# A change to a kernel

A Trainium2 kernel in raw Bass. Each change is traced through the code before it is run; then its result is given, and at the end why.

## The inputs

From the reference program:

~~~python
kernel_name = 'mk_metaformer_d4_conv_nhwc256_r4_f9f41d'
~~~

The reference program's inputs, by name, type and shape:

~~~text
x: float32 [2, 16, 16, 64]
L0_conv_in_proj_w: float32 [64, 256]
L0_conv_conv_w: float32 [128, 128, 3, 3]
L0_conv_conv_b: float32 [128]
L0_conv_xproj_w: float32 [192, 128]
L0_conv_dt_w: float32 [4, 128, 16]
L0_conv_dt_b: float32 [4, 128]
L0_conv_A_logs: float32 [4, 128, 16]
L0_conv_Ds: float32 [4, 128]
L0_conv_out_proj_w: float32 [128, 64]
L0_ffn_Wr: float32 [64, 8]
L0_ffn_br: float32 [8]
L0_ffn_ln_g: float32 [8, 64]
L0_ffn_ln_b: float32 [8, 64]
L0_ffn_W1: float32 [8, 64, 256]
L0_ffn_b1: float32 [8, 256]
L0_ffn_W2: float32 [8, 256, 64]
L0_ffn_b2: float32 [8, 64]
L1_conv_qkv_w: float32 [192, 64]
L1_conv_qkv_b: float32 [192]
L1_conv_proj_w: float32 [64, 64]
L1_conv_proj_b: float32 [64]
L1_conv_rpb: float32 [8, 13, 13]
L1_ffn_Wg: float32 [64, 8]
L1_ffn_bg: float32 [8]
L1_ffn_W1: float32 [8, 64, 256]
L1_ffn_b1: float32 [8, 256]
L1_ffn_W2: float32 [8, 256, 64]
L1_ffn_b2: float32 [8, 64]
L2_conv_W1: float32 [64, 16]
L2_conv_b1: float32 [16]
L2_conv_W2: float32 [16, 36]
L2_conv_b2: float32 [36]
L2_ffn_gate_w: float32 [64, 8]
L2_ffn_gate_b: float32 [8]
L2_ffn_w1: float32 [8, 64, 256]
L2_ffn_b1: float32 [8, 256]
L2_ffn_w2: float32 [8, 256, 64]
L2_ffn_b2: float32 [8, 64]
L3_conv_W: float32 [64, 64]
L3_ffn_gate_w: float32 [64, 16]
L3_ffn_gate_b: float32 [16]
L3_ffn_w1: float32 [16, 64, 128]
L3_ffn_w2: float32 [16, 64, 128]
L3_ffn_w3: float32 [16, 128, 64]
~~~

## The kernel

This version passes the check below. Parts that the changes do not touch are left out, as marked.

~~~python
from contextlib import ExitStack
import concourse.bass as bass
from concourse import mybir
import numpy as np
ALU = mybir.AluOpType
ACT = mybir.ActivationFunctionType
F32 = mybir.dt.float32
BF16 = mybir.dt.bfloat16
X_AXIS = mybir.AxisListType.X
P = 128
BATCH, SIDE, CH = 2, 16, 64
TOKENS = BATCH * SIDE * SIDE
TB = TOKENS // P
HALVES = P // CH
BANK = 512
IMAGES, HALF, TPI = BATCH, TOKENS // BATCH, TOKENS // BATCH // P
BIG = 1.0e30
FLT_MAX = 3.4028234663852886e38
INNER, STATE, RANK, DIRS = 128, 16, 16, 4
TILE_CH = P // STATE
GROUPS = 4
PER_GROUP = 32 // TILE_CH
SEQ = SIDE * SIDE
PAIRS_PER_DIR = GROUPS * PER_GROUP // 2
PAIRS = DIRS * PAIRS_PER_DIR
HC_SLOTS = 4
PAD = SIDE + 2
HEADS, HEAD_CH, WIN = 8, 8, 7
KEY_ROWS = 11
KEYS = KEY_ROWS * SIDE
KEY_HALF = KEYS // 2
# ... lines 32 to 38 left out
E_OF = [8, 8, 8, 16]
LN_OF_FFN = [1, 3, 5, 7]
EPS = [1e-6, 1e-5, 1e-6, 1e-5, 1e-6, 1e-5, 1e-6, 1e-5]
NORMS = [(n, im) for n in range(1, 6) for im in range(IMAGES)] + [(6, 0), (7, 0), (6, 1), (7, 1)]
RING = 8
# ... lines 44 to 54 stand in the diff
    ctx = ExitStack()
    with ctx:
        def sb(name, shape, dt=F32):
            return ctx.enter_context(nc.sbuf_tensor(name, shape, dt))
        def sem(name):
            return ctx.enter_context(nc.semaphore(name))
        ps = ctx.enter_context(nc.psum_tensor("ps", [P, 8, BANK], F32))
        def bank(i):
            return ps[:, i, :]
        def decay_banks(i):
            return ps[:, 2 * (i % 2):2 * (i % 2) + 2, :]
        def input_bank(i):
            return 6 if i == 1 else 4
# ... lines 68 to 78 stand in the diff
            return v[:, HALF * im:HALF * im + HALF]
        def of_image(im):
            return range(TPI * im, TPI * im + TPI)
# ... lines 82 to 93 left out
        state_sum = k32("state_sum").rearrange("p (m c) -> p m c", c=32)
# ... lines 95 to 99 left out
        def col(name, i=0):
            o = COLS_AT[name][0] + i
            return cols[:, o:o + 1]
        def colv(name):
            o, n = COLS_AT[name]
            return cols[:, o:o + n]
# ... lines 106 to 110 left out
        xt = sb("xt", [P, TOKENS])
        stats = sb("stats", [P, TB, 6])
        mv = sb("mv", [P, TB, 2])
        ve = sb("ve", [P, 2, TB])
        rstd = sb("rstd", [P, 2, TB])
        sq = sb("sq", [P, TB])
# ... lines 117 to 120 left out
        aneg = sb("aneg", [P, 64])
        w_out = sb("w_out", [P, CH])
        idle = sb("idle", [P, 512], BF16)
        wr = [sb(f"wr_{f}", [P, E_OF[f]]) for f in range(4)]
        b1f = sb("b1f", [P, 16])
# ... lines 126 to 131 left out
        w_pt = sb("w_pt", [P, CH])
        arena = sb("arena", [P, ARENA])
# ... lines 134 to 140 stand in the diff
        xp = view(18944 + 2048, 2 * PAD * PAD).rearrange("p (b h w) -> p b h w", b=2, h=PAD)
        states = [view(o, 1024).rearrange("p (s l) -> p s l", s=2) for o in (25088, 26112, 31232, 32256, 15616, 16640)]
        copied = [view(o, 1024).rearrange("p (s l) -> p s l", s=2) for o in (7168, 8192)]
        w_in = view(27136, 2 * INNER)
        w_conv = view(27392, TAPS * INNER).rearrange("p (s c) -> p s c", s=TAPS)
        w_xdt = view(28544, DIRS * P)[0:RANK].rearrange("p (k c) -> p k c", k=DIRS)
        w_dt = view(29056, DIRS * P)[0:RANK].rearrange("p (k c) -> p k c", k=DIRS)
        w_fdt = view(29568, DIRS * P).rearrange("p (k c) -> p k c", k=DIRS)
# ... lines 149 to 155 stand in the diff
        four = [view(6144 + 512 * q, 512) for q in range(4)]
        gate = view(9728, 1024).rearrange("p (r l) -> p r l", r=2)
        w1 = [sb("w1_0", [P, 8 * P])[:], view(11264, 1024), view(12288, 1024), view(13312, 2048)]
        w2 = [sb("w2_0", [P, 16, CH])[:]] + [view(19456 + 1024 * f, 1024).rearrange("p (b c) -> p b c", c=CH) for f in range(3)]
        qf = view(0, 1024).rearrange("p (a l) -> p a l", a=2)
        kf = view(1024, 1024).rearrange("p (a l) -> p a l", a=2)
# ... lines 162 to 171 stand in the diff
        ex = sb("ex", [P, 64]); ww = sb("ww", [P, 64]); wr1 = sb("wr1", [P, 64]); wr2 = sb("wr2", [P, 64])
# ... lines 173 to 180 left out
        spread_var, unscale_ready, half_ready = sem("spread_var"), sem("unscale_ready"), sem("half_ready")
        var_ready, rstd_ready, ln_ready = sem("var_ready"), sem("rstd_ready"), sem("ln_ready")
        xt_padded, w_i2_padded = sem("xt_padded"), sem("w_i2_padded")
        xt_ps, resid = [sem("xt_ps_0"), sem("xt_ps_1")], sem("resid")
        xt_sb = [sem("xt_sb_act"), sem("xt_sb_dve")]
        zeroed = sem("zeroed")
# ... lines 187 to 193 stand in the diff
        b1f_ready, hc_last = sem("b1f_ready"), sem("hc_last")
        bc_ps, bc_sb, diag_ready = sem("bc_ps"), sem("bc_sb"), sem("diag_ready")
        first_cols_zero, bias_half = sem("first_cols_zero"), sem("bias_half")
        dspread, uspread, exp_done = sem("dspread"), sem("uspread"), sem("exp_done")
        mul_done, scan_done, hc_done, sum_done = sem("mul_done"), sem("scan_done"), sem("hc_done"), sem("sum_done")
        gated_ready, proj_ps = sem("gated_ready"), sem("proj_ps")
# ... lines 200 to 203 left out
        logits_read = sem("logits_read")
        oh_ready, count_ps = sem("oh_ready"), sem("count_ps")
        pool_mul, copied_ps, copied_sb = sem("pool_mul"), sem("copied_ps"), sem("copied_sb")
# ... lines 207 to 219 left out
        def probs_copy(eng, u):
# ... lines 221 to 223 left out
            src, dst = bank(5 + u % 2)[0:KEY_HALF], pt[:, u % 4]
            if u % 2 == 0:
                eng.activation(dst, src, ACT.Copy).then_inc(pt_sb[0], 1)
# ... lines 227 to 232 stand in the diff
            return v.rearrange("p (h w) -> p h w", h=SIDE)
        def grid(v):
            return v.rearrange("p (b h w) -> p b h w", b=2, h=SIDE)
        def delta_u(eng, k):
            if k == 2:
                eng.wait_ge(u_ready, 1)
            elif k:
# ... lines 240 to 246 stand in the diff
                sp.dma_start(dst, src).then_inc(load[name], 16)
# ... lines 248 to 284 left out
        def _(pool):
            def norm_scale(n, im):
                tt = slice(TPI * im, TPI * im + TPI)
                pool.wait_ge(var_ready, norm_no(n, im) + 1)
                pool.tensor_tensor(rstd[:, 0, tt], ve[:, 0, tt], mhalf[:, 0, tt], ALU.pow).then_inc(rstd_ready, 1)
            def unscaled(im):
                tt = slice(TPI * im, TPI * im + TPI)
                pool.wait_ge(spread_var, im + 1)
                pool.tensor_tensor(unscale[:, tt], ve[:, 1, tt], mhalf[:, 1, tt], ALU.pow).then_inc(unscale_ready, 1)
            pool.memset(mhalf[:, 0], -0.5).then_inc(pool_step, 1)
            pool.memset(idle[:], 0.0).then_inc(pool_step, 1)
            pool.memset(xt[:], 0.0).then_inc(xt_padded, 1)
            pool.memset(xp, 0.0).then_inc(zeroed, 1)
            pool.memset(mhalf[:, 1], 0.5).then_inc(half_ready, 1)
            pool.wait_ge(pool_step, 1)
# ... lines 300 to 313 stand in the diff
                if i == 0:
                    pool.wait_ge(bc_sb, 2)
                elif i % PAIRS_PER_DIR == 0:
                    pool.wait_ge(bc_sb, 2 * k + 2)
# ... lines 318 to 340 stand in the diff
                pool.wait_ge(inverse, v + 1)
                w = pr[:, 4 * (v % 4):4 * (v % 4) + 4]
                pool.tensor_tensor(w, w, spread_last(rrec[:, 4 * v:4 * v + 4], KEYS), ALU.mult).then_inc(normed, 1)
# ... lines 344 to 355 left out
        def _(act):
            act.wait_ge(xt_padded, 1)
            def turned(n):
                m = P if n % 2 else CH
                act.wait_ge(xt_ps[0], n + 1)
                act.activation(xt[0:m, 0:HALF], turn_bank(n, 0)[0:m, 0:HALF], ACT.Copy).then_inc(xt_sb[0], 1)
# ... lines 362 to 364 left out
            act.activation(aexp[:], bank(4)[:, 0:64], ACT.Exp).then_inc(aexp_ready, 1)
# ... lines 366 to 371 stand in the diff
            act.preload_act_table_set("softplus")
            for k in range(DIRS):
                act.wait_ge(dts_ps, k + 1)
                act.activation(dd[:, k, 0], bank(k), ACT.Softplus, bias=col("dt_b", k)).then_inc(delta_ready, 1)
# ... lines 376 to 379 left out
            def input_copy(turn):
                n, s = divmod(turn, 2)
                act.wait_ge(copied_ps, turn + 1)
                if n >= 2:
                    act.wait_ge(pool_mul, n - 1)
                act.activation(copied[n % 2][:, s], bank(7), ACT.Copy).then_inc(copied_sb, 1)
            def decays(i):
# ... lines 387 to 392 stand in the diff
                    a = decay_banks(i)[:, s].rearrange("p (b l) -> p b l", b=2)[:, :, 1:SEQ]
                    act.activation(a, a, ACT.Exp, scale=aneg[:, q:q + 1]).then_inc(exp_done, 1)
            decays(0)
            bc_copy(1)
            for i in range(1, PAIRS):
# ... lines 398 to 402 left out
                if i == 2:
                    act.wait_ge(u_back_ready, 1)
                    act.activation(grid(u[:, 3]), columns_first(u[:, 1]), ACT.Copy).then_inc(u_back_ready, 1)
                if k < DIRS - 1 and ii in (4, 6):
# ... lines 407 to 412 stand in the diff
                for j in range(16):
# ... lines 414 to 428 left out
            def second_gate(f, im):
                act.wait_ge(gap, IMAGES * f + im + 1)
                if f != 2:
                    tt = slice(TPI * im, TPI * im + TPI)
                    act.activation(th[:, tt], m2[:, tt], ACT.Tanh, scale=-0.5).then_inc(gap_act, 1)
# ... lines 434 to 449 stand in the diff
            act.preload_act_table(ACT.Exp)
# ... lines 451 to 512 left out
        def _(pe):
            def keep_warm(n, into=5):
                for _ in range(n):
                    pe.matmul(bank(into), idle[:, 0:P], idle[:], start=True, stop=True)
            def turn(n, im):
                m = P if n % 2 else CH
                for t in of_image(im):
                    pe.wait_ge(ln_ready, t + 1 if n == 0 else TPI * norm_no(n, im) + TPI + t % TPI + 1)
                    last = pe.transpose(turn_bank(n, im)[0:m, (t % TPI) * P:(t % TPI + 1) * P], xn[:, t, 0:m], ident)
                last.then_inc(xt_ps[im], 1)
            def turned(n, im):
                pe.wait_ge(xt_sb[im], n + 1)
            def got(*names):
                for n in names:
                    pe.wait_ge(load[n], 16)
# ... lines 528 to 532 left out
            def folded_delta(k):
                return pe.matmul(bank(5)[:, k * P:(k + 1) * P], w_xdt[:, k], w_dt[:, k], start=True, stop=True)
            got("alog")
# ... lines 536 to 549 stand in the diff
                dy, dx = divmod(s, 3)
# ... lines 551 to 559 stand in the diff
                if q > 1:
# ... lines 561 to 566 left out
            def direct_input():
                pe.wait_ge(diag_ready, 1)
                for a in range(2):
                    pe.matmul(bank(6), d_mix[:, a], u[:, 2 * a], start=(a == 0), stop=False, skip_group_check=True)
# ... lines 571 to 576 stand in the diff
            bc_mm(0)
            def w1_block(f, blk):
                p, q = divmod(blk, 4)
                half, o = (q // 2, (2 * p + q % 2) * P) if f < 3 else (blk // 16, blk % 16 * P)
                return w1[f][CH * half:CH * half + CH, o:o + P]
            def bias_blocks(n):
# ... lines 583 to 586 left out
                half = n // 4
# ... lines 588 to 598 left out
            def delta_known(i, v):
                k, first = divmod(i, PAIRS_PER_DIR)
                if first == 0 and v == 0:
                    pe.wait_ge(delta_ready, k + 1)
# ... lines 603 to 614 stand in the diff
                last.then_inc(uspread, 1)
# ... lines 616 to 627 left out
            def spread_to_copy(turn):
                n, s = divmod(turn, 2)
                j = ON_POOL[n]
                k = j // PAIRS_PER_DIR
# ... lines 632 to 637 stand in the diff
            def sum_states(q):
# ... lines 639 to 656 stand in the diff
            spread_delta(0)
            spread_input(1)
            pe.wait_ge(bc_sb, 1)
            spread_input(0)
# ... lines 661 to 677 stand in the diff
                if i in TURNS:
                    spread_to_copy(TURNS.index(i))
# ... lines 680 to 698 stand in the diff
                    last = pe.matmul(logits_bank(f, im)[:, (t % TPI) * n:(t % TPI + 1) * n], xt[:, t * P:(t + 1) * P], wr[f][:],
                                     start=True, stop=True)
                last.then_inc(logits, 1)
            def hidden(f, im, p):
                base = 16 * (IMAGES * f + im)
                for j in (4 * p, 4 * p + 2):
                    if j >= 4:
                        pe.wait_ge(hid_ready, base + j - 2)
                    blk = 4 * p + (j % 4) // 2
                    pe.matmul(bank(1 + j % 4)[:, 0:HALF], w1_block(f, blk), img(xt[0:CH], im), start=True, stop=True)\
                      .then_inc(hid_ps, 1)
                    pe.matmul(bank(2 + j % 4)[:, 0:HALF], w1_block(f, blk + 2), img(xt[CH:P], im), start=True, stop=True)\
                      .then_inc(hid_ps, 1)
            def down(f, im, p):
                stage = IMAGES * f + im
                base = 16 * stage
                if p >= 2:
                    pe.wait_ge(yb_dve if p % 2 else yb_act, 2 * stage + p // 2)
                for q in range(4):
                    j = 4 * p + q
                    pe.wait_ge(hid_ready, base + j + 1)
                    o = CH * (q % 2)
                    last = pe.matmul(ps[o:o + CH, 5 + p % 2, 0:HALF], w2[f][:, 4 * p + 2 * (q % 2) + q // 2], hid[:, j],
                                     start=(q < 2), stop=(q >= 2), skip_group_check=True)
                last.then_inc(y_ready, 1)
            def output_turn(f, im, p):
                stage = IMAGES * f + im
                pe.wait_ge(yb_dve if p % 2 else yb_act, 2 * stage + p // 2 + 1)
                if p == 0:
                    pe.wait_ge(logits_read, stage + 1)
                    if f == 2:
                        pe.wait_ge(count_read, im + 1)
                if p < 3 and 3 * stage + p:
                    pe.wait_ge(comb, 3 * stage + p)
                for t in range(TPI):
                    last = pe.transpose(bank(7 if p < 3 else 0)[:, t * P:(t + 1) * P], yb[:, p, t * P:(t + 1) * P], ident)
                last.then_inc(y_turned, 1)
# ... lines 736 to 744 left out
            def experts(f, im, ahead):
# ... lines 746 to 757 stand in the diff
                    attention_out(1)
# ... lines 759 to 843 left out
            def values_of_four(v):
# ... lines 845 to 849 left out
                for w in range(TPI):
                    for kb in range(2):
                        for n in range(2):
                            for i, h in enumerate(pair(v + n)[1]):
                                o, c = 32 * (h % 4), HALF * (h // 4) + P * w
                                last = pe.matmul(ps[o:o + 32, 7, c:c + P], vz[:, 2 * (TPI * im + w) + kb, h],
# ... lines 856 to 862 stand in the diff
            scores(0)
            scores(1)
            pe.wait_ge(comb, 3 * IMAGES)
# ... lines 866 to 1001 left out
        def _(dve):
# ... lines 1003 to 1006 left out
            def settle():
                dve.wait_ge(dve_step, steps[0])
            def link(ins):
                mark(ins)
                settle()
            def norm(n, im):
                src = x[:, n]
                tt = slice(TPI * im, TPI * im + TPI)
                dve.wait_ge(resid, norm_no(n, im))
                for t in of_image(im):
                    mark(dve.bn_stats(stats[:, t], src[:, t]))
                settle()
                for t in of_image(im):
                    mark(dve.bn_aggr(mv[:, t], stats[:, t]))
                settle()
                if n == 1:
                    dve.tensor_scalar(ve[:, 0, tt], mv[:, tt, 1], 1.0 + EPS[1], EPS[1] * EPS[1], ALU.mult, ALU.add).then_inc(var_ready, 1)
                else:
                    dve.tensor_scalar(ve[:, 0, tt], mv[:, tt, 1], EPS[n], None, ALU.add).then_inc(var_ready, 1)
            def normed_rows(n, im):
                tt = slice(TPI * im, TPI * im + TPI)
                dve.wait_ge(rstd_ready, norm_no(n, im) + 1)
                for t in of_image(im):
                    w = 2 if n % 2 else 1
                    last = dve.tensor_scalar(xn[:, t, 0:w * CH].rearrange("p (w c) -> p w c", c=CH),
# ... lines 1032 to 1042 stand in the diff
                dve.tensor_copy(xt[0:m, HALF:], turn_bank(n, 1)[0:m, 0:HALF]).then_inc(xt_sb[1], 1)
            dve.wait_ge(load["x"], 16)
# ... lines 1045 to 1055 left out
            turned(0)
            dve.wait_ge(zeroed, 1)
# ... lines 1058 to 1065 stand in the diff
                mark(dve.tensor_scalar(d_mix[:, a], ident, col("ds", 2 * a), None, ALU.mult))
            settle()
            for a in range(2):
# ... lines 1069 to 1081 stand in the diff
            dve.wait_ge(delta_ready, DIRS)
            zero_first_columns(1)
            dve.wait_ge(bc_ps, 1)
            dve.tensor_copy(bc[:, 0, 0], bank(5)).then_inc(bc_sb, 1)
            def times_b(i):
# ... lines 1087 to 1133 stand in the diff
                ee = slice(n * im, n * im + n)
                stage = IMAGES * f + im
                dve.wait_ge(load["rows"], 16)
                dve.wait_ge(logits, stage + 1)
                from_pe = logits_bank(f, im)[:, 0:n]
                if f == 0:
# ... lines 1140 to 1142 left out
                    dve.wait_ge(logits_read, stage + 1)
                    link(dve.tensor_tensor(lg[:, ee], lg[:, ee], row(f"br_{f}")[:, 0:n], ALU.add))
                else:
                    dve.tensor_tensor(lg[:, ee], from_pe, row(f"br_{f}")[:, 0:n], ALU.add).then_inc(logits_read, 1)
# ... lines 1147 to 1152 stand in the diff
                if f == 2:
                    dve.tensor_tensor(tiles(oh16[:, ee], TPI), tiles(c1[:, ee], TPI), spread_last(i1[:, tt], e_n), ALU.is_equal)\
# ... lines 1155 to 1158 left out
                else:
# ... lines 1160 to 1165 stand in the diff
                tt = slice(TPI * im, TPI * im + TPI)
                ee = slice(n * im, n * im + n)
                stage = IMAGES * f + im
# ... lines 1169 to 1201 left out
            def weigh(f, im, src, e, out_, first, end, done):
                n, e_n = LN_OF_FFN[f], E_OF[f]
                for t in range(TPI):
                    in0 = src[:, t]
                    w = ww[:, n_weight(f, im, t, e):n_weight(f, im, t, e) + 1]
                    if not first:
                        dve.wait_ge(*added[t])
                        ins = dve.scalar_tensor_tensor(out=out_[:, t], in0=in0, scalar=w, in1=out_[:, t], op0=ALU.mult, op1=ALU.add)
                    elif f == 2:
                        ins = dve.tensor_scalar(out_[:, t], in0, w, None, ALU.mult)
                    else:
                        ins = dve.scalar_tensor_tensor(out=out_[:, t], in0=in0, scalar=w, in1=x[:, n, TPI * im + t],
# ... lines 1214 to 1253 left out
            def experts(f, im):
# ... lines 1255 to 1262 left out
                else:
                    norm(n + 1, 0)
# ... lines 1265 to 1270 stand in the diff
                if im == 0:
# ... lines 1272 to 1314 left out
            def attended(im):
                tt = slice(TPI * im, TPI * im + TPI)
                dve.wait_ge(apr_ps, im + 1)
# ... lines 1318 to 1325 stand in the diff
            masked_scores(0)
# ... lines 1327 to 1486 left out
        for half, tap in enumerate(taps):
# ... lines 1488 to 1518 left out
    w_in = a["L0_conv_in_proj_w"]
# ... lines 1520 to 1522 left out
    half = xproj.shape[0] // 2
# ... lines 1524 to 1566 left out
    of = np.where(rows < 0, 0, rows // (TAPS * CH // INV_GROUPS) * TAPS + rows % TAPS)
# ... lines 1568 to 1596 left out
~~~

## The check

Each version is built for the chip and then run in the instruction-level simulator with its race detector on. The run must end, and the outputs must be finite and agree with the reference within bounds. A version can fail by a data race, a semaphore race, a deadlock, NaN or inf, wrong values, a read of memory that it has not written, or a refusal by the build. The simulator fills memory that was never written with NaN and refuses most reads of bytes that still belong to an earlier tile.

## Change 1, to the kernel above

~~~diff
--- before.py
+++ after.py
@@ -44,11 +44,17 @@
 HC_ON_DVE = 1
 WARM_NORM = 17
 STATE_SLOTS = 6
-BIAS_AT = [23, 24, 25, 28, 29, 30, 31, 31]
+BIAS_AT = [23, 24, 24, 25, 25, 26, 26, 27]
+WHOLE = PAIRS - PAIRS_PER_DIR
+UNITS_PER_IMAGE = PAIRS_PER_DIR // IMAGES
 COPIED_AT = [(1, 2), (4, 6), (9, 10), (12, 14), (17, 18), (20, 22)]
 ON_POOL = [last + 5 for _, last in COPIED_AT]
 TURNS = [turn for both in COPIED_AT for turn in both]
 BC_AT = [PAIRS_PER_DIR * k + ii for k in range(DIRS - 1) for ii in (3, 5)]
+def image_of(i):
+    return (i - WHOLE) // UNITS_PER_IMAGE if i >= WHOLE else None
+def tiles_done(i):
+    return 2 * min(i, WHOLE) + 4 * max(i - WHOLE, 0)
 def products_by_dve(i):
     return sum(p not in ON_POOL for p in range(i + 1))
 def build(nc, d, out):
@@ -68,11 +74,15 @@
         def turn_bank(n, im):
             if n == 0:
                 return bank(im)
+            if (n, im) == (1, 0):
+                return bank(7)
             if (n, im) in ((4, 1), (5, 0)):
                 return bank(7)
             if (n, im) == (7, 0):
                 return bank(3)
             return bank(0)
+        def gated_bank(im):
+            return bank(0) if im else bank(7)
         def logits_bank(f, im):
             return bank(7) if (f, im) in ((0, 0), (2, 0), (3, 0)) else bank(0)
         def img(v, im):
@@ -134,7 +144,8 @@
         def view(at, n):
             return arena[:, at:at + n]
         u = view(0, 2048).rearrange("p (k l) -> p k l", k=DIRS)
-        zs = view(2048, 512)
+        zs = sb("zs", [P, TOKENS])[:]
+        gated = sb("gated", [P, TOKENS])[:]
         dd = view(2560, 4096).rearrange("p (k v l) -> p k v l", k=DIRS, v=2)
         spread = view(6656, PER_GROUP * P).rearrange("p (m c) -> p m c", c=P)
         bc = view(18944, 4096).rearrange("p (k v l) -> p k v l", k=DIRS, v=2)
@@ -149,7 +160,6 @@
         d_mix = view(15360, 2 * P).rearrange("p (k c) -> p k c", k=2)
         alog = view(30592, P)[0:64]
         hc = view(27136, HC_SLOTS * 1024).rearrange("p (b s l) -> p b s l", b=HC_SLOTS, s=2)
-        gated = view(2560, 512)
         hid = view(0, 16 * HALF).rearrange("p (r l) -> p r l", l=HALF)
         yb = view(4096, 8 * HALF).rearrange("p (q l) -> p q l", l=HALF)
         y_sum = view(10752, 128).rearrange("p (t c) -> p t c", c=CH)
@@ -162,10 +172,12 @@
         sm = view(5120, 16 * KEYS).rearrange("p (r k) -> p r k", r=16)
         pr = view(7936, 16 * KEYS).rearrange("p (r k) -> p r k", r=16)
         pt = view(23688, 4 * 512)[0:KEY_HALF].rearrange("p (r l) -> p r l", r=4)
-        vz = view(26248, 2048)[0:KEY_HALF].rearrange("p (u h c) -> p u h c", u=8, h=HEADS)
+        vz_all = sb("vz_all", [P, 2048])
+        vz = vz_all[0:KEY_HALF].rearrange("p (u h c) -> p u h c", u=8, h=HEADS)
         at = view(28296, 1024).rearrange("p (i l) -> p i l", i=2)
-        xpp = view(22528, 2 * PAD * PAD).rearrange("p (b h w) -> p b h w", b=2, h=PAD)
-        ih = view(23176, 512)
+        xpp_all = sb("xpp_all", [P, 2 * PAD * PAD])
+        xpp = xpp_all[:].rearrange("p (b h w) -> p b h w", b=2, h=PAD)
+        ih = sb("ih", [P, 512])[:]
         prod = view(23688, 5 * 512).rearrange("p (r l) -> p r l", r=5)
         lg = sb("lg", [P, 64]); dl = sb("dl", [P, 64]); c1 = sb("c1", [P, 64]); oh1 = sb("oh1", [P, 64])
         d2 = sb("d2", [P, 64]); g2 = sb("g2", [P, 64]); c2 = sb("c2", [P, 64]); oh2 = sb("oh2", [P, 64])
@@ -187,7 +199,7 @@
         prep_ps, fdt_ps, aexp_ready, aneg_ready = sem("prep_ps"), sem("fdt_ps"), sem("aexp_ready"), sem("aneg_ready")
         fdt_sb, bias_seen, w1_scaled = sem("fdt_sb"), sem("bias_seen"), sem("w1_scaled")
         xi_ps, z_ps, xp_ready, conv_ps, u0_ready = sem("xi_ps"), sem("z_ps"), sem("xp_ready"), sem("conv_ps"), sem("u0_ready")
-        zs_ready, z_read = sem("zs_ready"), sem("z_read")
+        zs_ready = sem("zs_ready")
         rev_ps, u_ready, dts_ps, delta_ready = sem("rev_ps"), sem("u_ready"), sem("dts_ps"), sem("delta_ready")
         delta_u_ready = [sem(f"delta_u_{k}") for k in range(DIRS)]
         u_back_ready = sem("u_back_ready")
@@ -227,6 +239,19 @@
             else:
                 eng.tensor_copy(dst, src).then_inc(pt_sb[1], 1)
         pt_sb = [sem("pt_sb_act"), sem("pt_sb_dve")]
+        def segments(v):
+            return v.rearrange("p s (j l) -> p (s j) l", l=SEQ)
+        def states_of(i):
+            h = states[i % STATE_SLOTS]
+            return h if i < WHOLE else segments(h)
+        def hc_of(i):
+            h = hc[:, i % HC_SLOTS]
+            return h if i < WHOLE else segments(h)
+        def token_row(i, v):
+            k = i // PAIRS_PER_DIR
+            if i < WHOLE:
+                return bc[:, k, v].unsqueeze(1).to_broadcast([P, 2, 2 * SEQ])
+            return img(bc[:, k, v], image_of(i)).unsqueeze(1).to_broadcast([P, 4, SEQ])
         def columns_first(v):
             return v.rearrange("p (b h w) -> p b w h", b=2, h=SIDE)
         def square_of(v):
@@ -240,7 +265,9 @@
                 eng.wait_ge(u_back_ready, 1 + k // 2)
             eng.wait_ge(delta_ready, k + 1)
             eng.tensor_tensor(dd[:, k, 1], dd[:, k, 0], u[:, k], ALU.mult).then_inc(delta_u_ready[k], 1)
-        pair_tiles = [[(2 * (i % 2) + s, (i % PAIRS_PER_DIR) // 2) for s in range(2)] for i in range(PAIRS)]
+        pair_tiles = [[(2 * (i % 2) + s, (i % PAIRS_PER_DIR) // 2) for s in range(2)] for i in range(WHOLE)]
+        four_tiles = [[[(2 * (i % 2) + s, 2 * ((i % UNITS_PER_IMAGE) // 2) + j) for s in range(2)] for j in range(2)]
+                      for i in range(PAIRS)]
         @block.sync
         def _(sp):
             def get(name, dst, src):
@@ -300,14 +327,18 @@
             pool.wait_ge(var_ready, 1)
             pool.tensor_tensor(rstd[:, 0], ve[:, 0], mhalf[:, 0], ALU.pow).then_inc(rstd_ready, 1)
             pool.memset(w_i2[:], 0.0).then_inc(w_i2_padded, 1)
+            pool.wait_ge(xp_ready, 1)
+            pool.memset(vz_all[0:KEY_HALF], 0.0).then_inc(zeroed, 1)
+            pool.memset(xpp_all[:], 0.0).then_inc(zeroed, 1)
+            pool.memset(ih, 1.0).then_inc(zeroed, 1)
             def times_b_on_pool(n):
                 j = ON_POOL[n]
                 k = j // PAIRS_PER_DIR
                 pool.wait_ge(bc_sb, 2 * k + 1)
                 pool.wait_ge(copied_sb, 2 * n + 2)
                 pool.wait_ge(hc_done, j - STATE_SLOTS + 1)
-                b_all = bc[:, k, 0].unsqueeze(1).to_broadcast([P, 2, 2 * SEQ])
-                pool.tensor_tensor(states[j % STATE_SLOTS], copied[n % 2], b_all, ALU.mult).then_inc(pool_mul, 1)
+                inputs = copied[n % 2] if j < WHOLE else segments(copied[n % 2])
+                pool.tensor_tensor(states_of(j), inputs, token_row(j, 0), ALU.mult).then_inc(pool_mul, 1)
             delta_u(pool, 2)
             for i in range(PAIRS - HC_ON_DVE):
                 k = i // PAIRS_PER_DIR
@@ -318,23 +349,20 @@
                 if i >= HC_SLOTS:
                     pool.wait_ge(sum_done, (i - HC_SLOTS) // 2 + 1)
                 pool.wait_ge(scan_done, i + 1)
-                c_all = bc[:, k, 1].unsqueeze(1).to_broadcast([P, 2, 2 * SEQ])
-                pool.tensor_tensor(hc[:, i % HC_SLOTS], states[i % STATE_SLOTS], c_all, ALU.mult).then_inc(hc_done, 1)
+                pool.tensor_tensor(hc_of(i), states_of(i), token_row(i, 1), ALU.mult).then_inc(hc_done, 1)
+                if i == PAIRS - 4:
+                    norm_scale(1, 0)
+                if i == PAIRS - 3:
+                    pool.wait_ge(half_ready, 1)
+                    unscaled(0)
                 if i == 0:
                     delta_u(pool, 1)
                 if i == 2:
                     delta_u(pool, 3)
                 if i + 5 in ON_POOL:
                     times_b_on_pool(ON_POOL.index(i + 5))
-            norm_scale(1, 0)
-            pool.wait_ge(half_ready, 1)
-            unscaled(0)
             norm_scale(1, 1)
             unscaled(1)
-            pool.wait_ge(sum_done, PAIRS // 2)
-            pool.memset(view(26248, 2048)[0:KEY_HALF], 0.0).then_inc(zeroed, 1)
-            pool.memset(view(22528, 2 * PAD * PAD), 0.0).then_inc(zeroed, 1)
-            pool.memset(ih, 1.0).then_inc(zeroed, 1)
             norm_scale(2, 0)
             norm_scale(2, 1)
             for v in range(IMAGES * HEAD_PAIRS):
@@ -366,6 +394,8 @@
             act.wait_ge(aexp_ready, 1)
             act.activation(aneg[:], aexp[:], ACT.Copy, scale=-1.0).then_inc(aneg_ready, 1)
             act.preload_act_table(ACT.Silu)
+            act.wait_ge(z_ps, 1)
+            act.activation(zs, bank(6), ACT.Silu).then_inc(zs_ready, 1)
             act.wait_ge(load["cols"], 16)
             act.wait_ge(conv_ps, 1)
             act.activation(u[:, 0], bank(3), ACT.Silu, bias=col("conv_b")).then_inc(u0_ready, 1)
@@ -387,6 +417,15 @@
                 k = i // PAIRS_PER_DIR
                 if i == 0:
                     act.wait_ge(aneg_ready, 1)
+                if i >= WHOLE:
+                    for s in range(2):
+                        act.wait_ge(dspread, tiles_done(i) + 3 + s)
+                        for j in range(2):
+                            g, m = four_tiles[i][j][s]
+                            q = 16 * k + PER_GROUP * g + m
+                            a = decay_banks(i)[:, s, SEQ * j + 1:SEQ * j + SEQ]
+                            act.activation(a, a, ACT.Exp, scale=aneg[:, q:q + 1]).then_inc(exp_done, 1)
+                    return
                 for s, (g, m) in enumerate(pair_tiles[i]):
                     act.wait_ge(dspread, 2 * i + s + 1)
                     q = 16 * k + PER_GROUP * g + m
@@ -407,6 +446,11 @@
                     bc_copy(2 * (k + 1) + (ii == 6))
                 if i - 1 in TURNS:
                     input_copy(TURNS.index(i - 1))
+                if i >= PAIRS - 4:
+                    p = i - (PAIRS - 4)
+                    act.wait_ge(bias_seen, 1)
+                    o = w1[0][:, 2 * p * P:(2 * p + 2) * P]
+                    act.activation(o, o, ACT.Copy, scale=col("ln_g", p)).then_inc(w1_scaled, 1)
             def experts(f, im, func):
                 stage = IMAGES * f + im
                 base = 16 * stage
@@ -434,16 +478,8 @@
                 else:
                     ee = slice(16 * im, 16 * im + 16)
                     act.activation(ex[:, ee], dl[:, ee], ACT.Exp).then_inc(gap_act, 1)
-            act.preload_act_table(ACT.Silu)
-            act.wait_ge(z_read, 1)
-            act.activation(zs, zs, ACT.Silu).then_inc(zs_ready, 1)
-            act.wait_ge(bias_seen, 1)
-            for p in range(4):
-                o = w1[0][:, 2 * p * P:(2 * p + 2) * P]
-                last = act.activation(o, o, ACT.Copy, scale=col("ln_g", p))
-            last.then_inc(w1_scaled, 1)
+            turned(1)
             act.preload_act_table(ACT.Gelu)
-            turned(1)
             act.wait_ge(b1f_ready, 1)
             experts(0, 0, ACT.Gelu)
             experts(0, 1, ACT.Gelu)
@@ -536,14 +572,13 @@
             pe.transpose(bank(4)[:, 0:64], alog, ident[0:64, 0:64]).then_inc(prep_ps, 1)
             got("w_xdt", "w_dt")
             folded_delta(0)
+            folded_delta(1).then_inc(fdt_ps, 1)
             got("w_in")
             for im in range(IMAGES):
                 turned(0, im)
             pe.wait_ge(xt_padded, 1)
             pe.matmul(bank(1), w_in[:, 0:INNER], xt[:], start=True, stop=True).then_inc(xi_ps, 1)
-            for k in range(1, DIRS):
-                last = folded_delta(k)
-            last.then_inc(fdt_ps, 1)
+            pe.matmul(bank(6), w_in[:, INNER:], xt[:], start=True, stop=True).then_inc(z_ps, 1)
             got("w_conv")
             pe.wait_ge(xp_ready, 1)
             for s in range(TAPS):
@@ -551,9 +586,10 @@
                 last = pe.matmul(bank(3), w_conv[:, s], xp[:, :, dy:dy + SIDE, dx:dx + SIDE],
                                  start=(s == 0), stop=(s == TAPS - 1))
             last.then_inc(conv_ps, 1)
-            pe.matmul(bank(6), w_in[:, INNER:], xt[:], start=True, stop=True).then_inc(z_ps, 1)
+            pe.wait_ge(fdt_sb, 1)
+            folded_delta(2)
+            folded_delta(3).then_inc(fdt_ps, 1)
             pe.wait_ge(u0_ready, 1)
-            pe.wait_ge(fdt_sb, 1)
             def dts(k):
                 pe.matmul(bank(k), w_fdt[:, k], u[:, 0 if k < 2 else 2], start=True, stop=True).then_inc(dts_ps, 1)
             def bc_mm(q):
@@ -571,6 +607,7 @@
             dts(0)
             dts(1)
             pe.wait_ge(u_ready, 1)
+            pe.wait_ge(fdt_sb, 2)
             dts(2)
             dts(3)
             got("w_bc")
@@ -603,12 +640,28 @@
                 elif first == 0:
                     pe.wait_ge(delta_u_ready[k], 1)
             def spread_delta(i):
+                if i >= WHOLE:
+                    for j in range(2):
+                        for s, (g, m) in enumerate(four_tiles[i][j]):
+                            rows_ = slice(32 * g, 32 * g + 32)
+                            src = img(dd[rows_, i // PAIRS_PER_DIR, 0], image_of(i))[:, 1:SEQ]
+                            dst = decay_banks(i)[:, s, SEQ * j + 1:SEQ * j + SEQ]
+                            pe.matmul(dst, spread[rows_, m], src, start=True, stop=True).then_inc(dspread, 1)
+                    return
                 for s, (g, m) in enumerate(pair_tiles[i]):
                     rows_ = slice(32 * g, 32 * g + 32)
                     src = dd[rows_, i // PAIRS_PER_DIR, 0].rearrange("p (b l) -> p b l", b=2)[:, :, 1:SEQ]
                     dst = decay_banks(i)[:, s].rearrange("p (b l) -> p b l", b=2)[:, :, 1:SEQ]
                     pe.matmul(dst, spread[rows_, m], src, start=True, stop=True).then_inc(dspread, 1)
             def spread_input(i):
+                if i >= WHOLE:
+                    for j in range(2):
+                        for s, (g, m) in enumerate(four_tiles[i][j]):
+                            rows_ = slice(32 * g, 32 * g + 32)
+                            last = pe.matmul(bank(input_bank(i) + s)[:, SEQ * j:SEQ * j + SEQ], spread[rows_, m],
+                                             img(dd[rows_, i // PAIRS_PER_DIR, 1], image_of(i)), start=True, stop=True)
+                    last.then_inc(uspread, 1)
+                    return
                 for s, (g, m) in enumerate(pair_tiles[i]):
                     rows_ = slice(32 * g, 32 * g + 32)
                     last = pe.matmul(bank(input_bank(i) + s), spread[rows_, m], dd[rows_, i // PAIRS_PER_DIR, 1], start=True, stop=True)
@@ -632,6 +685,14 @@
                 pe.wait_ge(delta_u_ready[k], 1)
                 pe.wait_ge(bc_sb, 2 + sum(at < TURNS[turn] for at in BC_AT))
                 pe.wait_ge(copied_sb, turn) if turn else pe.wait_ge(u_back_ready, 1)
+                if j >= WHOLE:
+                    for half in range(2):
+                        g, m = four_tiles[j][half][s]
+                        rows_ = slice(32 * g, 32 * g + 32)
+                        last = pe.matmul(bank(7)[:, SEQ * half:SEQ * half + SEQ], spread[rows_, m],
+                                         img(dd[rows_, k, 1], image_of(j)), start=True, stop=True)
+                    last.then_inc(copied_ps, 1)
+                    return
                 g, m = pair_tiles[j][s]
                 rows_ = slice(32 * g, 32 * g + 32)
                 pe.matmul(bank(7), spread[rows_, m], dd[rows_, k, 1], start=True, stop=True).then_inc(copied_ps, 1)
@@ -639,18 +700,26 @@
                 for i in (2 * q, 2 * q + 1):
                     if i < PAIRS - HC_ON_DVE:
                         pe.wait_ge(hc_done, i + 1)
-                    for s, (g, m) in enumerate(pair_tiles[i]):
+                    for s in range(2):
                         if i >= PAIRS - HC_ON_DVE:
                             pe.wait_ge(hc_last, 2 * (i - (PAIRS - HC_ON_DVE)) + s + 1)
-                        last = pe.matmul(ps[32 * g:32 * g + 32, 6, :], state_sum[:, m], hc[:, i % HC_SLOTS, s],
-                                         start=False, stop=(q == PAIRS // 2 - 1), skip_group_check=True)
+                        if i < WHOLE:
+                            g, m = pair_tiles[i][s]
+                            last = pe.matmul(ps[32 * g:32 * g + 32, 6, :], state_sum[:, m], hc[:, i % HC_SLOTS, s],
+                                             start=False, stop=False, skip_group_check=True)
+                            continue
+                        for j in range(2):
+                            g, m = four_tiles[i][j][s]
+                            last = pe.matmul(img(ps[32 * g:32 * g + 32, 6, :], image_of(i)), state_sum[:, m],
+                                             hc[:, i % HC_SLOTS, s, SEQ * j:SEQ * j + SEQ],
+                                             start=False, stop=(i % UNITS_PER_IMAGE == UNITS_PER_IMAGE - 1), skip_group_check=True)
                 last.then_inc(sum_done, 1)
             def add_zeros():
                 for _ in range(3):
                     pe.matmul(bank(6), idle[:, 0:P], idle[:], start=False, stop=False, skip_group_check=True)
             got("spread")
             pe.wait_ge(aexp_ready, 1)
-            pe.wait_ge(z_read, 1)
+            pe.wait_ge(zs_ready, 1)
             delta_known(0, 1)
             pe.wait_ge(first_cols_zero, 1)
             delta_known(0, 0)
@@ -661,17 +730,31 @@
             pe.wait_ge(mul_done, 1)
             bc_mm(1)
             got("c16")
+            def project_gated(im):
+                got("w_out")
+                pe.wait_ge(gated_ready, im + 1)
+                for t in of_image(im):
+                    last = pe.matmul(gated_bank(im)[:, (t % TPI) * CH:(t % TPI + 1) * CH], gated[:, t * P:(t + 1) * P], w_out[:],
+                                     start=True, stop=True)
+                last.then_inc(proj_ps, 1)
             for i in range(PAIRS):
                 k, ii = divmod(i, PAIRS_PER_DIR)
+                if i == PAIRS - 3:
+                    pe.wait_ge(b1f_ready, 1)
+                    project_gated(0)
                 if i + 1 < PAIRS:
                     spread_ahead(i + 1)
+                if i == PAIRS - 2:
+                    turn(1, 0)
                 if i == 0:
                     reversed_input()
                     direct_input()
-                elif i not in BIAS_AT or i % 2 == 0:
+                else:
                     add_zeros()
-                if i >= 3 and i % 2:
+                if i >= 3 and i % 2 and i < PAIRS - 4:
                     sum_states((i - 3) // 2)
+                if i == PAIRS - 4:
+                    sum_states((i - 2) // 2)
                 if k < DIRS - 1 and ii in (3, 5):
                     pe.wait_ge(copied_sb, sum(turn < i for turn in TURNS))
                     bc_mm(2 * (k + 1) + (ii == 5))
@@ -680,19 +763,6 @@
                 for n, pair_no in enumerate(BIAS_AT):
                     if pair_no == i:
                         bias_blocks(n)
-            pe.wait_ge(mul_done, products_by_dve(PAIRS - 1))
-            keep_warm(6, 5)
-            sum_states(PAIRS // 2 - 1)
-            got("w_out")
-            for im in range(IMAGES):
-                pe.wait_ge(gated_ready, im + 1)
-                for t in of_image(im):
-                    last = pe.matmul(bank(1 + im)[:, (t % TPI) * CH:(t % TPI + 1) * CH], gated[:, t * P:(t + 1) * P], w_out[:],
-                                     start=True, stop=True)
-                last.then_inc(proj_ps, 1)
-            keep_warm(WARM_NORM, 5)
-            turn(1, 0)
-            turned(1, 0)
             def logits_of(f, im):
                 n = E_OF[f]
                 for t in of_image(im):
@@ -746,12 +816,8 @@
                 n = LN_OF_FFN[f]
                 stage = IMAGES * f + im
                 got(f"wr_{f}", f"w2_{f}", f"w1_{f}")
-                if stage == 0:
-                    pe.wait_ge(w1_scaled, 1)
                 if im == 0:
                     hidden(f, 0, 0)
-                if stage == 0:
-                    logits_of(0, 0)
                 if f == 2:
                     position_count(im)
                 if stage == 2:
@@ -856,7 +922,31 @@
                                                  pt[:, 2 * n + i, (2 * w + kb) * P:(2 * w + kb + 1) * P],
                                                  start=(kb == 0), stop=(kb == 1), skip_group_check=True)
                 last.then_inc(pv, 2)
-            experts(0, 0, lambda: hidden(0, 1, 0))
+            turned(1, 0)
+            logits_of(0, 0)
+            sum_states(PAIRS // 2 - 2)
+            got("wr_0", "w2_0", "w1_0")
+            pe.wait_ge(w1_scaled, 4)
+            pe.wait_ge(scan_done, PAIRS)
+            hidden(0, 0, 0)
+            sum_states(PAIRS // 2 - 1)
+            hidden(0, 0, 1)
+            project_gated(1)
+            down(0, 0, 0)
+            hidden(0, 0, 2)
+            down(0, 0, 1)
+            output_turn(0, 0, 0)
+            turn(1, 1)
+            hidden(0, 0, 3)
+            down(0, 0, 2)
+            turned(1, 1)
+            logits_of(0, 1)
+            output_turn(0, 0, 1)
+            down(0, 0, 3)
+            hidden(0, 1, 0)
+            output_turn(0, 0, 2)
+            pe.wait_ge(logits_read, 2)
+            output_turn(0, 0, 3)
             experts(0, 1, lambda: queries_keys(0))
             got("w_v", "w_pr")
             projected_values(0)
@@ -1032,11 +1122,12 @@
                                              x[:, n, t].unsqueeze(1).to_broadcast([P, w, CH]),
                                              mv[:, t, 0:1], rstd[:, 0, t:t + 1], ALU.subtract, ALU.mult)
                     last.then_inc(ln_ready, 1)
-                if n == 1:
-                    link(dve.tensor_scalar(ve[:, 1, tt], mv[:, tt, 1], EPS[1], None, ALU.add))
-                    link(dve.reciprocal(sq[:, tt], ve[:, 1, tt]))
-                    link(dve.tensor_tensor(sq[:, tt], sq[:, tt], mv[:, tt, 1], ALU.mult))
-                    dve.tensor_scalar(ve[:, 1, tt], sq[:, tt], EPS[1], None, ALU.add).then_inc(spread_var, 1)
+            def spread_variance(im):
+                tt = slice(TPI * im, TPI * im + TPI)
+                link(dve.tensor_scalar(ve[:, 1, tt], mv[:, tt, 1], EPS[1], None, ALU.add))
+                link(dve.reciprocal(sq[:, tt], ve[:, 1, tt]))
+                link(dve.tensor_tensor(sq[:, tt], sq[:, tt], mv[:, tt, 1], ALU.mult))
+                dve.tensor_scalar(ve[:, 1, tt], sq[:, tt], EPS[1], None, ALU.add).then_inc(spread_var, 1)
             def turned(n):
                 m = P if n % 2 else CH
                 dve.wait_ge(xt_ps[1], n + 1)
@@ -1058,8 +1149,11 @@
             dve.wait_ge(xi_ps, 1)
             dve.tensor_copy(xp[:, :, 1:SIDE + 1, 1:SIDE + 1],
                             bank(1).rearrange("p (b h w) -> p b h w", b=2, h=SIDE)).then_inc(xp_ready, 1)
-            dve.wait_ge(fdt_ps, 1)
-            dve.tensor_copy(w_fdt.rearrange("p k c -> p (k c)"), bank(5)).then_inc(fdt_sb, 1)
+            def folded_copy(part):
+                dve.wait_ge(fdt_ps, part + 1)
+                dve.tensor_copy(w_fdt[:, 2 * part:2 * part + 2].rearrange("p k c -> p (k c)"),
+                                bank(5)[:, 2 * P * part:2 * P * part + 2 * P]).then_inc(fdt_sb, 1)
+            folded_copy(0)
             dve.wait_ge(load["cols"], 16)
             dve.wait_ge(load["c32"], 16)
             for a in range(2):
@@ -1069,13 +1163,12 @@
                 last = dve.scalar_tensor_tensor(out=d_mix[:, a], in0=anti, scalar=col("ds", 2 * a + 1),
                                                 in1=d_mix[:, a], op0=ALU.mult, op1=ALU.add)
             last.then_inc(diag_ready, 1)
+            folded_copy(1)
             dve.wait_ge(u0_ready, 1)
             dve.tensor_copy(grid(u[:, 2]), columns_first(u[:, 0])).then_inc(u_ready, 1)
             def zero_first_columns(n):
                 dve.memset(ps[:, 2 * n:2 * n + 2, :].rearrange("p s (b l) -> p (s b) l", l=SEQ)[:, :, 0:1], 0.0)\
                    .then_inc(first_cols_zero, 1)
-            dve.wait_ge(z_ps, 1)
-            dve.tensor_copy(zs, bank(6)).then_inc(z_read, 1)
             delta_u(dve, 0)
             dve.wait_ge(delta_ready, 2)
             zero_first_columns(0)
@@ -1087,47 +1180,52 @@
                 dve.wait_ge(uspread, 2 - i if i < 2 else products_by_dve(i))
                 if i == 1 or i % PAIRS_PER_DIR == 0:
                     dve.wait_ge(bc_sb, 2 * (i // PAIRS_PER_DIR) + 1)
-                b_all = bc[:, i // PAIRS_PER_DIR, 0].unsqueeze(1).to_broadcast([P, 2, 2 * SEQ])
                 if i >= STATE_SLOTS:
                     dve.wait_ge(hc_done, i - STATE_SLOTS + 1)
                 b0 = input_bank(i)
-                dve.tensor_tensor(states[i % STATE_SLOTS], ps[:, b0:b0 + 2, :], b_all, ALU.mult).then_inc(mul_done, 1)
-            times_b(1)
-            times_b(0)
-            for i in range(PAIRS):
-                if 1 <= i < PAIRS - 1 and i + 1 not in ON_POOL:
-                    times_b(i + 1)
-                if i in ON_POOL:
-                    dve.wait_ge(pool_mul, ON_POOL.index(i) + 1)
-                else:
-                    dve.wait_ge(mul_done, max(products_by_dve(i), 2))
-                dve.wait_ge(exp_done, 2 * i + 2)
-                h = states[i % STATE_SLOTS].rearrange("p s l -> p (s l)")
-                dve.tensor_tensor_scan(h, decay_banks(i).rearrange("p s l -> p (s l)"), h,
-                                       0.0, ALU.mult, ALU.add).then_inc(scan_done, 1)
-            c_all = bc[:, DIRS - 1, 1].unsqueeze(1).to_broadcast([P, 2, 2 * SEQ])
-            for i in range(PAIRS - HC_ON_DVE, PAIRS):
-                dve.wait_ge(scan_done, i + 1)
-                dve.wait_ge(sum_done, (i - HC_SLOTS) // 2 + 1)
-                for s in range(2):
-                    dve.tensor_tensor(hc[:, i % HC_SLOTS, s], states[i % STATE_SLOTS][:, s], c_all[:, s], ALU.mult).then_inc(hc_last, 1)
-            dve.wait_ge(bias_seen, 1)
-            dve.tensor_tensor(b1f[:], bank(7)[:, 0:16], colv("b1_0"), ALU.add).then_inc(b1f_ready, 1)
-            dve.wait_ge(sum_done, PAIRS // 2)
-            dve.wait_ge(zs_ready, 1)
-            for im in range(IMAGES):
-                dve.tensor_tensor(img(gated, im), img(bank(6), im), img(zs, im), ALU.mult).then_inc(gated_ready, 1)
+                inputs = ps[:, b0:b0 + 2, :]
+                dve.tensor_tensor(states_of(i), inputs if i < WHOLE else segments(inputs), token_row(i, 0), ALU.mult).then_inc(mul_done, 1)
             def add(n, im, src, sem_, count):
                 tt = slice(TPI * im, TPI * im + TPI)
                 dve.wait_ge(sem_, count)
                 dve.tensor_tensor(x[:, n + 1, tt], x[:, n, tt], src[:, 0:TPI * CH].rearrange("p (t c) -> p t c", t=TPI), ALU.add)\
                    .then_inc(resid, 1)
-            add(0, 0, bank(1), proj_ps, 1)
-            norm(1, 0)
-            add(0, 1, bank(2), proj_ps, 2)
-            normed_rows(1, 0)
-            norm(1, 1)
-            def router_top(f, im):
+            def gate_states(im):
+                dve.wait_ge(sum_done, PAIRS // 2 if im else (WHOLE + UNITS_PER_IMAGE) // 2)
+                dve.wait_ge(zs_ready, 1)
+                dve.tensor_tensor(img(gated, im), img(bank(6), im), img(zs, im), ALU.mult).then_inc(gated_ready, 1)
+            times_b(1)
+            times_b(0)
+            for i in range(PAIRS):
+                if i == PAIRS - 3:
+                    gate_states(0)
+                if i == PAIRS - 2:
+                    normed_rows(1, 0)
+                if 1 <= i < PAIRS - 1 and i + 1 not in ON_POOL:
+                    times_b(i + 1)
+                if i == PAIRS - 4:
+                    dve.wait_ge(bias_seen, 1)
+                    dve.tensor_tensor(b1f[:], bank(7)[:, 0:16], colv("b1_0"), ALU.add).then_inc(b1f_ready, 1)
+                if i == PAIRS - 3:
+                    add(0, 0, gated_bank(0), proj_ps, 1)
+                    norm(1, 0)
+                if i == PAIRS - 2:
+                    spread_variance(0)
+                if i in ON_POOL:
+                    dve.wait_ge(pool_mul, ON_POOL.index(i) + 1)
+                else:
+                    dve.wait_ge(mul_done, max(products_by_dve(i), 2))
+                dve.wait_ge(exp_done, tiles_done(i + 1))
+                h = states[i % STATE_SLOTS].rearrange("p s l -> p (s l)")
+                dve.tensor_tensor_scan(h, decay_banks(i).rearrange("p s l -> p (s l)"), h,
+                                       0.0, ALU.mult, ALU.add).then_inc(scan_done, 1)
+            last_c = img(bc[:, DIRS - 1, 1], 1).unsqueeze(1).to_broadcast([P, 2, SEQ])
+            for i in range(PAIRS - HC_ON_DVE, PAIRS):
+                dve.wait_ge(scan_done, i + 1)
+                dve.wait_ge(sum_done, (i - HC_SLOTS) // 2 + 1)
+                for s in range(2):
+                    dve.tensor_tensor(hc_of(i)[:, 2 * s:2 * s + 2], states_of(i)[:, 2 * s:2 * s + 2], last_c, ALU.mult).then_inc(hc_last, 1)
+            def router_max(f, im):
                 e_n = E_OF[f]
                 n = TPI * e_n
                 tt = slice(TPI * im, TPI * im + TPI)
@@ -1147,6 +1245,12 @@
                     dve.wait_ge(logits_read, stage + 1)
                 link(dve.tensor_reduce(m1[:, tt], tiles(lg[:, ee], TPI), X_AXIS, ALU.max))
                 link(dve.tensor_tensor(tiles(dl[:, ee], TPI), tiles(lg[:, ee], TPI), spread_last(m1[:, tt], e_n), ALU.subtract))
+            def router_first(f, im):
+                e_n = E_OF[f]
+                n = TPI * e_n
+                tt = slice(TPI * im, TPI * im + TPI)
+                ee = slice(n * im, n * im + n)
+                settle()
                 link(dve.scalar_tensor_tensor(out=c1[:, ee], in0=dl[:, ee], scalar=0.0, in1=rank_of[e_n][:, 0:n],
                                               op0=ALU.is_ge, op1=ALU.mult))
                 link(dve.tensor_reduce(i1[:, tt], tiles(c1[:, ee], TPI), X_AXIS, ALU.max))
@@ -1160,6 +1264,9 @@
                     link(dve.scalar_tensor_tensor(out=d2[:, ee], in0=oh1[:, ee], scalar=-BIG, in1=dl[:, ee],
                                                   op0=ALU.mult, op1=ALU.add))
                     dve.tensor_reduce(m2[:, tt], tiles(d2[:, ee], TPI), X_AXIS, ALU.max).then_inc(gap, 1)
+            def router_top(f, im):
+                router_max(f, im)
+                router_first(f, im)
             def router_second(f, im):
                 e_n = E_OF[f]
                 n = TPI * e_n
@@ -1265,6 +1372,8 @@
                     router_second(f, 1)
                     normed_rows(n + 1, 0)
                     router_weights(f, 1)
+                outputs_weighed(f, im)
+            def outputs_weighed(f, im):
                 biased_output(f, im, 1)
                 combine(f, im, 0)
                 combine(f, im, 1)
@@ -1318,8 +1427,17 @@
                 settle()
                 dve.tensor_tensor(x[:, 3, tt], with_bias(im)[0], bank(0)[:, 0:TPI * CH].rearrange("p (t c) -> p t c", t=TPI), ALU.add)\
                    .then_inc(resid, 1)
-            router_top(0, 0)
-            experts(0, 0)
+            router_max(0, 0)
+            gate_states(1)
+            router_first(0, 0)
+            add(0, 1, gated_bank(1), proj_ps, 2)
+            norm(1, 1)
+            router_second(0, 0)
+            normed_rows(1, 1)
+            router_weights(0, 0)
+            turned(1)
+            spread_variance(1)
+            outputs_weighed(0, 0)
             experts(0, 1)
             norm(2, 1)
             dve.wait_ge(load["rpb"], 16)
~~~

### Trace

1. Hunks in order.
   - Constants: `BIAS_AT`, `WHOLE` = 24, `UNITS_PER_IMAGE` = 4, `image_of`, `tiles_done`.
   - Banks: `turn_bank(1,0)` = 7, `gated_bank` = 7 or 0.
   - SBUF: `zs`, `gated`, `vz_all`, `xpp_all`, `ih` leave the arena. Semaphore `z_read` goes.
   - Helpers: `segments`, `states_of`, `hc_of`, `token_row`, `four_tiles`.
   - Pool: memsets move early; `norm_scale(1,0)` and `unscaled(0)` enter the pair loop.
   - ACT: `zs` comes straight from bank 6; four exponentials per late pair; `w1[0]` is scaled in four pieces; `turned(1)` precedes the Gelu preload.
   - PE: folded deltas split, z matmul earlier, per-image spreads and sums, `project_gated`, stage 0 written out.
   - DVE: `folded_copy`, `spread_variance`, `gate_states`, norm work inside the scan loop, router split.

2. Start of PE. `folded_delta(0)` and `(1)` fill bank 5 columns 0..255, and `fdt_ps` becomes 1. DVE copies them, and `fdt_sb` becomes 1. PE executes `pe.wait_ge(fdt_sb, 1)` before deltas 2 and 3, so no PE write meets that DVE read in bank 5. `dts(0)` and `dts(1)` use weights 0 and 1; `dts(2)` follows `pe.wait_ge(fdt_sb, 2)`. DVE's second copy waits for `fdt_ps` 2, which needs only the conv and `fdt_sb` 1. There is no cycle.

3. z path. The matmul into bank 6 increments `z_ps`; ACT reads it into `zs` and increments `zs_ready`. The next printed bank 6 write is `spread_input(1)`, behind `pe.wait_ge(zs_ready, 1)`. ACT waits for z before conv, and PE issues z before conv, so the order agrees.

4. Pool memsets. `zeroed` goes 1 (xp), then 2..4. DVE's `wait_ge(zeroed, 1)` could be met by the wrong memset only if the new ones preceded it. `pool.wait_ge(xp_ready, 1)` follows DVE's xp write, which itself waited for `zeroed` 1. That closes it, and the increment order matches the old one.

5. Tile coverage, direction 3.
   - i=24 has g 0,1 and m 0,1; i=25 has g 2,3 and m 0,1; i=26 has g 0,1 and m 2,3; i=27 has g 2,3 and m 2,3. That is all 16 tiles for image 0, and 28..31 repeat them for image 1.
   - The bank layout is two 256-column segments. Zero columns 0 and 256 from `zero_first_columns` still reset every sequence, since matmul and Exp touch only 1..255 of each segment.
   - `segments` gives [P,4,256], matching `token_row`'s [P,4,256].

6. Counts. `dspread` before i=24 is 48. PE increments in order j0s0, j0s1, j1s0, j1s1. ACT waits for 48+3 for s=0, which covers both s=0 segments, and for 48+4 for s=1. While PE still writes s=1, ACT is in another bank. `exp_done` after i=24 is 52 = `tiles_done(25)`; after 31 it is 80 = `tiles_done(32)`. Whole trips: i=0 gives 2 as before.

7. Copied pair 27. Turns 10 and 11 (i=20, 22) write both halves of bank 7 with image 0 data, then increment `copied_ps` once each. Pool multiplies `segments(copied[1])`. A `start=True` on the second half clears bits, not data, as the Trainium skill's PSUM page says, so the first half survives.

8. `sum_states` count. Odd i 3..27 give q 0..12, i=28 gives q=13, and the tail gives 14 and 15: sixteen in all. Pool hc(30) needs `sum_done` 14, available at PE i=28. DVE hc(31) needs 27//2+1 = 14.

9. Does DVE's image 0 read of bank 6 collide with `add_zeros`? `gate_states(0)` waits for `sum_done` 14, set by the last bank 6 matmul of PE trip 28. PE trip 29 begins with `b1f_ready` and `gated_ready` 1 before its next zeros. Closed. Quadrants 0 and 1 get `stop` False on their last image 0 sum (i=26). The skill states that `last_mm` has no observable effect, and these matmuls carry `skip_group_check=True`.

10. Cycle hunt at the end of the scan.
    - PE 29 waits for `gated_ready` 1, from the head of DVE 29. This needs hc_done 28, which Pool gives at 27.
    - DVE 29 `times_b(30)` needs the input spread of PE 28, issued before the projection. Then `add` needs `proj_ps` 1, and norm gives `var_ready`.
    - Pool sits in `norm_scale(1,0)` after hc(28); nothing on DVE 29 needs hc(29).
    - DVE 30 `normed_rows` needs that rstd, `times_b(31)` needs PE 29's spread, then `spread_variance(0)` frees Pool's `unscaled(0)` after hc(29).
    - PE 30 `turn(1,0)` waits for `ln_ready` 5 and 6, already given. No cycle.

11. Bank 7 hand-offs. Bias columns are read at DVE 28 and PE waits for `b1f_ready`; the projection is read by `add`, and `ln_ready` lies behind it; the transpose is read by ACT `turned(1)`, and PE waits `turned(1, 0)` before `logits_of(0, 0)`; `output_turn(0,0,0)` waits for `logits_read` 1. Each has a closing wait.

12. Banks 0..4 after the scan. `hidden(0,0,0)` writes 1..4 after `scan_done` 32, which covers decays, and inputs through `mul_done`. `project_gated(1)` and `turn(1,1)` use bank 0, the latter after `ln_ready` 7. `down(0,0,1)` writes bank 6 after `project_gated(1)` waited for `gated_ready` 2. `output_turn(0,0,3)` into bank 0 has the explicit `logits_read` 2.

13. w1 scaling. ACT i=28..31 each wait for `bias_seen`, scale one piece, and PE waits for `w1_scaled` 4. `bias_seen` comes with the last bias block at PE 27. Readers of the unscaled weights are finished.

14. Arena. `hid` 0..4095 and `yb` 4096..6143 overlap u and dd. ACT writes hid only after `hid_ps`, and those matmuls follow the last dd reads in PE order; matmuls complete in order. `gated` no longer overlaps dd.

15. Stage 0 order. `router_max` waits for logits 1; `gate_states(1)` waits for `sum_done` 16, which PE reaches with no ACT hidden result needed. `router_first` then gives `gap` 1, before `proj_ps` 2 is waited for. `turn(1,1)` needs `router_second`; the place of ACT's `second_gate` in the j loop is left out. The place of the second image's router in `outputs_weighed`, and the SP load waits that might name `gated_ready` or `resid`, are also left out.

16. Space grows by 2+2+8+2.5+2 KiB. The arena needs at least 33280 words (130 KiB); the total cannot be formed.

17. Weighing. Every printed hand-off closes. The riskiest new access is the mid-scan DVE read of bank 6 image 0, closed by `pe.wait_ge(gated_ready, im + 1)` at PE trip 29. The leftover risk is an unseen load wait or the ACT gate position. The forecast is a pass.

Verdict before the run: it passes the check (chance of passing: 76 in 100).

### Result

The version failed with a data race.

~~~text
RaceCondition: Single-core race (core 0)
READ(wr_0) without proper synchronization with prior op WRITE(wr_0) that updates l_wr_0 to 16, but this READ only waited on l_wr_0 >= 0. The prior op is SDMA packets on HWDGE queue of SP (qSPDynamicHW) engines 0,1,2,3,4,5,6,7,8,9,10,11,12,13,14,15 (#15 on engine 0).
Prior Instruction I-67 :  SP DMACopy out=[dt.float32@wr_0_set:[[8, 128], [1, 8]]] in=[dt.float32@in_wr_0_set:[[8, 128], [1, 8]]] queue=qSPDynamicHW mode=Copy oob_is_err=True cce_op=AluOpType.bypass single_packet=False ant_dge_precooked=True  update:S[l_wr_0]+=16
Current Instruction I-1481 :  PE Matmult wait:S[xt_sb_act]>=2 out=[dt.float32@ps_set+3584:[[4096, 128], [1, 8]]] in=[dt.float32@wr_0_set:[[8, 128], [1, 8]], dt.float32@xt_set:[[512, 128], [1, 128]]] start_tensor_calc=True stop_tensor_calc=True tile_size=(128, 128) tile_position=(0, 0) 
~~~

## Trying a fix

PE instruction I-1481 reads `wr_0` while having waited only for `l_wr_0` >= 0. The write it can meet is I-67, the SP DMA that adds 16 to `l_wr_0`. The output at `ps_set+3584` is bank 7, so the instruction is the first matmul of `logits_of(0, 0)`. Its wait `xt_sb_act` >= 2 comes from `turned(1, 0)`. Before the change, `experts` called `got` with `wr_0` before the logits. The written-out stage 0 puts `got("wr_0", "w2_0", "w1_0")` after `logits_of(0, 0)` and `sum_states(PAIRS // 2 - 2)`. A repair must make PE wait for `wr_0` before that read. `w2_0` and `w1_0` are first needed here by later matmuls, so their wait can stay. `logits_of(0, 1)` already follows, and `project_gated` waits for `w_out` first.

~~~diff
--- before.py
+++ after.py
@@ -924,7 +924,8 @@
                 last.then_inc(pv, 2)
             turned(1, 0)
+            got("wr_0")
             logits_of(0, 0)
             sum_states(PAIRS // 2 - 2)
-            got("wr_0", "w2_0", "w1_0")
+            got("w2_0", "w1_0")
             pe.wait_ge(w1_scaled, 4)
             pe.wait_ge(scan_done, PAIRS)
~~~

PE now waits for `l_wr_0` >= 16, the full count of I-67, before either logits matmul of image 0; PE order covers image 1. `wr_0` has its own SBUF tensor, so its load most likely needs no late event and no cycle arises. No count or space total changes. The remaining risk is a second fault behind the first, in the left-out gate placement or in a later bank hand-off. A pass is more likely than not. Chance of passing: 77 in 100.

The patched version passed the check.

The pass confirms that a wait for the load of `wr_0` ahead of `logits_of(0, 0)` closes the race; the patched version was not run on a chip. The patch cures the fault and adds no wait beyond the one this read needs. The whole change stays, and the waits for `w2_0` and `w1_0` still follow `sum_states(PAIRS // 2 - 2)`. The whole `got` line could also have moved up. That the load of `wr_0` needs no late event was a hedged guess at left-out SP lines.

## Why change 1 failed

The rule comes from the message: a read needs a wait on the load's completion count, or another wait that covers the same write. The Trainium skill's DMA page agrees that only the full 16 means that all data has landed. In the earlier kernel the line `got(f"wr_{f}", f"w2_{f}", f"w1_{f}")` in `experts` protected the same matmuls.

On a chip the missing order is real, since queues are independent and no printed PE wait ahead of the read covers this load. The load is issued early and the read comes after PE's loop over the pairs, so stale weights are unlikely in practice; not run on a chip.

The trace in hindsight. Step 11 closed bank 7 by its waits and named `logits_of(0, 0)` only as a PSUM access; it never asked who writes `wr[0]`. Steps 13 and 15 followed `w1_scaled` and `logits` and also passed over the SBUF operand. The printed `logits_of` body reads `wr[f][:]` and has no wait of its own among the printed lines.

Step 17's "Every printed hand-off closes" is false, since the hand-off from the load of `wr_0` to `logits_of(0, 0)` was open, and so its forecast of a pass was wrong. It placed the leftover risk in "an unseen load wait", though the misplaced wait was printed. Steps 9 and 12 hold. Step 14 closes the reuse of u and dd by `hid` only for PE readers. Step 16's arena floor holds by the printed views: `pt` and `at` end lower, and `states` at 32256 ends at 33280.

To carry over. To carry over: when a shared helper's sequence is written out by hand, list each wait the helper made and check that it, or another wait that covers the same earlier access, still precedes the engine's first read or write that it guards, for SBUF weights as well as PSUM banks.
